# A change to a kernel

A Trainium2 kernel in raw Bass. Each change is traced through the code before it is run; then its result is given, and at the end why.

## The inputs

From the reference program:

~~~python
kernel_name = 'mk_vit_tower_postln_d1_tok_img768_r4_7d75a7'
~~~

The reference program's inputs, by name, type and shape:

~~~text
x: float32 [64, 3, 224, 224]
L0_tok_cls_token: float32 [1, 1, 192]
L0_tok_W: float32 [192, 6912]
L0_tok_b: float32 [192]
L0_attn_W_attn: float32 [192, 576]
L0_attn_b_attn: float32 [576]
L0_attn_W_proj: float32 [192, 192]
L0_attn_b_proj: float32 [192]
L0_ffn_ln1_g: float32 [192]
L0_ffn_ln1_b: float32 [192]
L0_ffn_qkv_w: float32 [576, 192]
L0_ffn_proj_w: float32 [192, 192]
L0_ffn_proj_b: float32 [192]
L0_ffn_ln2_g: float32 [192]
L0_ffn_ln2_b: float32 [192]
L0_ffn_gate_w: float32 [8, 192]
L0_ffn_gate_b: float32 [8]
L0_ffn_w1: float32 [8, 768, 192]
L0_ffn_b1: float32 [8, 768]
L0_ffn_w2: float32 [8, 192, 768]
L0_ffn_b2: float32 [8, 192]
~~~

## The kernel

This version passes the check below. Parts that the changes do not touch are left out, as marked.

~~~python
from contextlib import ExitStack
import numpy as np
import concourse.bass as bass
from concourse import mybir
F32 = mybir.dt.float32
I32 = mybir.dt.int32
ALU = mybir.AluOpType
ACT = mybir.ActivationFunctionType
AX_X = mybir.AxisListType.X
P = 128
BATCH, CHANNELS, SIDE = 64, 3, 224
IMGS = BATCH * CHANNELS
HALF = SIDE // 2
CROP = 192
FREQ = CROP // 2 + 1
PAIR = 2 * FREQ
BINS = 16
BIN = CROP * CROP // BINS
CHUNKS = BIN // 2 // P
DIM = 192
SEQ = BINS + 1
# ... lines 22 to 27 left out
TOKENS = BATCH * SEQ
HEADS, HEAD = 12, 16
KH = DIM // 2
HPH = HEADS // 2
# ... lines 32 to 35 left out
LANE = P // LANES
HS = HPH * SEQ
SCALE = HEAD ** -0.5
EXPERTS, HIDDEN, TOPK = 8, 768, 2
HT = HIDDEN // P
REST = DIM - P
W1_COLS = HIDDEN + HIDDEN // 2 + HT
TT = -(-TOKENS // P)
TPAD = TT * P
TC = 3 * P
NC = TT // 3
MT = TOKENS * TOPK // P + EXPERTS - 1
SHARE_T = TT - 1
TAIL = TOKENS - SHARE_T * P
def constants():
    y = np.arange(HALF)[:, None] + 0.5
    k = np.arange(FREQ)[None, :]
    angle = 2.0 * np.pi * ((2 * y * k) % (2 * SIDE)) / (2 * SIDE)
    dft = np.concatenate([np.cos(angle), np.sin(angle)], 1).astype(np.float32)
    gy, gx = np.meshgrid(np.arange(CROP), np.arange(CROP), indexing="ij")
    dist = np.sqrt((gx - CROP / 2.0) ** 2 + (gy - CROP / 2.0) ** 2).reshape(-1)
    order = np.argsort(dist, kind="stable")
    ky, kx = (gy - CROP // 2).reshape(-1)[order], (gx - CROP // 2).reshape(-1)[order]
    rec = (np.abs(kx) * FREQ + np.abs(ky)).reshape(BINS, BIN)
    sign = (ky * kx < 0).astype(np.int64).reshape(BINS, BIN)
    axis = ((ky == 0) | (kx == 0)).reshape(BINS, BIN)
    first = np.append(2 * np.arange(BIN // 2 - 1) + 1, 0)
    second = np.append(2 * np.arange(BIN // 2 - 1) + 2, BIN - 1)
    fits = (rec[:, first] == rec[:, second]) & ((sign[:, first] != sign[:, second]) | axis[:, first])
    pairs = np.argsort(~fits.all(0), kind="stable")
# ... lines 66 to 70 left out
    index[patch_bin, patch_pair] = RECORDS + np.arange(len(patch_bin))
    swap = np.where(fits, sign[:, first], 0)
    by_step = lambda a: a.reshape(BINS // 2, 2, CHUNKS, P).transpose(3, 0, 2, 1).reshape(P, 2 * BINS // 2 * CHUNKS)
    patch_index = np.zeros((2, PATCHES * P), np.int64)
    patch_swap = np.zeros((2, PATCHES * P), np.int64)
    for n, at in enumerate((first, second)):
        patch_index[n, :len(patch_bin)] = rec[patch_bin, at[patch_pair]]
        patch_swap[n, :len(patch_bin)] = sign[patch_bin, at[patch_pair]]
    by_patch = lambda a: a.reshape(2, PATCHES, P).transpose(2, 1, 0).reshape(P, 2 * PATCHES)
    rank_row = np.concatenate([by_step(index), by_patch(patch_index)], 1).astype(np.int32)
    swap = np.concatenate([by_step(swap), by_patch(patch_swap)], 1)
    swaps = np.stack([swap, 1 - swap], 1).astype(np.float32)
    rank = np.stack([first, second]).reshape(2, CHUNKS, P)
    pos = np.arange(SEQ)[:, None].astype(np.float32)
    div = np.exp(np.arange(0, DIM, 2).astype(np.float32) * (-np.log(10000.0) / DIM))
# ... lines 86 to 88 left out
    lane, key = np.arange(P) % LANE, np.arange(SEQ)
    causal = np.where((lane[:, None] >= key[None, :]) | (lane[:, None] >= SEQ), 0.0, -1e30).astype(np.float32)
    spread = (lane[:, None] == np.arange(HS)[None, :] % SEQ).astype(np.float32)
    own_v = (np.arange(HS)[:, None] // SEQ == np.arange(DIM)[None, :] // HEAD % HPH).astype(np.float32)
    n = np.arange(P)
    e = np.arange(EXPERTS)
    return {"dft": dft, "rank_row": np.ascontiguousarray(rank_row), "swaps": swaps, "rank": rank, "causal": causal, "spread": spread, "own_v": own_v, "identity": np.eye(P, dtype=np.float32),
            "ring_pos": pe[1:].reshape(BINS // 2, 2, 1, DIM).repeat(BATCH, 2).transpose(1, 2, 0, 3).reshape(
                P, BINS // 2, DIM),
# ... lines 98 to 103 stand in the diff
def at_least(eng, sem, n):
    if not (isinstance(n, int) and n <= 0):
        eng.wait_ge(sem, n)
def pipeline(eng, step, first, loops, end):
# ... lines 108 to 117 left out
GROUPS = IMGS // G_IMGS
# ... lines 119 to 125 left out
PIECES = 8
PIECE = FREQ // PIECES
STORES = 16 * (PIECES + 2)
Y_RING, FOLD_RING, A_RING, UV_RING, SS_RING = 4, 2, 4, 2, 2
# ... lines 130 to 133 left out
def spectrum(nc, ctx, sem, xh, table, dft_in, power, w_tok, wt, wt_in, load_constants):
    sb = lambda name, shape, dt=F32: ctx.enter_context(nc.sbuf_tensor(name, shape, dt))
    R = power[0:FREQ].rearrange("p u (k s b) -> p u k s b", s=2, b=BATCH)
    img = sb("img", [HALF, Y_RING, 2, G_IMGS * SIDE])
    fold = sb("fold", [HALF, FOLD_RING, 2, G_IMGS * SIDE])
    dft = sb("dft", [HALF, PAIR])
# ... lines 140 to 144 left out
    ps1 = ctx.enter_context(nc.psum_tensor("ps1", [P, 2, 2, 512], F32))
    ps2 = ctx.enter_context(nc.psum_tensor("ps2", [P, 2, 2, 512], F32))
# ... lines 147 to 161 left out
    def program_sync(sp):
        sp.dma_start(dft[:, :], dft_in).then_inc(dft_in_s, 16)
        sp.sem_inc(root_room, R_GROUPS)
        def load(g, j):
            at_least(sp, fold_done, g - Y_RING + 1)
            at_least(sp, odd_fold, g - Y_RING + 1)
            sp.dma_start(img[:, j % Y_RING, :, :].rearrange("p h n -> p h n"),
                         xh[:, :, bass.ds(g * G_IMGS * SIDE, G_IMGS * SIDE)].rearrange("h p n -> p h n")
                         ).then_inc(img_in[j % Y_RING], 16)
# ... lines 171 to 180 left out
        at = Y_RING
        for p in range(PASSES - 1):
# ... lines 183 to 187 left out
            at = min(first + PIECES, GROUPS)
# ... lines 189 to 292 left out
    def program_vector(dve):
# ... lines 294 to 305 left out
        def combine(u, j):
# ... lines 307 to 311 left out
            for part, op in ((0, ALU.subtract), (1, ALU.add)):
# ... lines 313 to 325 left out
def tokens_of_rings(nc, ctx, sem, rank_row, swaps, index_in, a, table, raw, wt, wt_in, x_all, spare, W, xT, spectrum_done):
    ps = W["psum"]
    sb = lambda name, shape, dt=F32: ctx.enter_context(nc.sbuf_tensor(name, shape, dt))
    RING, SCALED, SWAPPED = 6, 3, 3
# ... lines 330 to 335 left out
    tok = x_all[:, 0:BINS // 2, :]
    batchT = sb("batchT", [KH + 1, 2, 2, P])
    in_x = x_all.rearrange("p t e -> p (t e)")
# ... lines 339 to 342 left out
    ring_pos = W["z"].rearrange("p t e -> p (t e)")[:, 0:BINS // 2 * DIM].rearrange("p (q e) -> p q e", e=DIM)
    b_tok = sb("b_tok", [P, DIM])
    cls = sb("cls", [BATCH, DIM])
    cls_pos = sb("cls_pos", [BATCH, DIM])
    gathered = [sem(f"gathered{i}") for i in range(RING)]
# ... lines 348 to 356 left out
    PAIRS = BINS // 2
    STEPS = PAIRS * CHUNKS
    PATCH_AT = 2
    def by_pairs(eng, step):
        def pair(q, jq):
# ... lines 362 to 368 stand in the diff
                         (cls[:, :], a["cls"].to_broadcast([BATCH, DIM])),
                         (cls_pos[:, :], a["cls_pos"].to_broadcast([BATCH, DIM]))):
            sp.dma_start(dst, src).then_inc(adds_in, 16)
        for t in range(PATCHES):
# ... lines 373 to 375 left out
        ones = a["all_ones"].rearrange("(h p) n -> h (p n)", h=2)[:, 0:xT.shape[2]]
        sp.dma_start(xT[KH:KH + 1], ones[None, :, :]).then_inc(W["pads_set"], 16)
        sp.wait_ge(cls_set, 2)
        sp.dma_start(raw.rearrange("(b s) e -> b s e", s=SEQ)[:, 0, :], cls[:, :]).then_inc(cls_stored, 16)
    def store_tokens(sp):
        sp.wait_ge(tok_out, PAIRS)
# ... lines 382 to 384 left out
    def program_pool(pool):
        pool.wait_ge(index_in, 32)
        spectrum_done(pool)
        def patch_ends():
            for t in range(PATCHES):
                for e in range(2):
                    pool.indirect_dma_start(
                        out=ends(t)[:, e, :], out_offset=None, in_=table[0:RECORDS, :],
                        in_offset=bass.IndirectOffsetOnAxis(
                            ap=rank_row[:, 2 * STEPS + 2 * t + e, None], axis=0)).then_inc(ends_in[t], 16)
        def step(n, j):
# ... lines 396 to 401 left out
            for half in range(2):
                pool.indirect_dma_start(
                    out=rows[:, j % RING, half, :], out_offset=None,
                    in_=table[0:RECORDS if j < PLAIN else ROWS, :],
                    in_offset=bass.IndirectOffsetOnAxis(ap=rank_row[:, 2 * j + half, None], axis=0)
                ).then_inc(gathered[j % RING], 16)
        for n in range(STEPS):
            step(n, n)
    def by_position(buf, first, count):
        return buf[0:KH, :, 0:TOKENS].rearrange("p h (b s) -> p h s b", s=SEQ)[:, :, bass.ds(first, count), :]
    def lanes_at(first, count):
        return xT[0:KH].rearrange("p h (b s) -> p h s b", s=LANE)[:, :, bass.ds(first, count), :]
    def program_tensor(pe):
        pe.wait_ge(wt_in, 16 * CHANNELS)
        def turn(b, j):
# ... lines 417 to 424 left out
            for h in range(2):
                last = pe.transpose(ps[0:KH, 2, h * P:h * P + rows_of], source[:, h * KH:(h + 1) * KH],
                                    W["identity"][0:rows_of, 0:rows_of])
            last.then_inc(turned, 1)
        def project(b, j):
            pe.wait_ge(batch_set, b + 1)
            at_least(pe, q_out, b)
            at_least(pe, k_out, 2 * b)
            n = BATCH if isinstance(b, int) and b == 0 else P
            for t in range(4):
                for h in range(2):
                    last = pe.matmul(ps[0:KH, 3 + t // 2, t % 2 * P:t % 2 * P + n], W["wqk"][0:KH + h, h, t * KH:(t + 1) * KH],
                                     batchT[0:KH + h, j % 2, h, 0:n], start=(h == 0), stop=(h == 1))
            last.then_inc(batch_mm, 1)
        def step(n, j, pair):
            q, chunk = j // CHUNKS, j % CHUNKS
            if q == 0 and chunk == CLS_TURN_AT:
# ... lines 442 to 449 stand in the diff
            for c in range(CHANNELS):
                for s in range(2):
                    last = pe.matmul(ps[:, q % 2, 0:DIM],
                                     points[:, j % SWAPPED, c, s].rearrange("p h b -> p (h b)"), wt[:, c, s, chunk, :],
                                     start=(chunk == 0 and c == 0 and s == 0),
                                     stop=(chunk == CHUNKS - 1 and c == CHANNELS - 1 and s == 1))
# ... lines 456 to 462 stand in the diff
        def batch_copies(b, j):
            if isinstance(b, int) and b == 0:
                act.wait_ge(W["in"], W["in_n"])
            cls_batch = isinstance(b, int) and b == 0
            first, count = (0, 1) if cls_batch else (2 * b - 1, 2)
            n = count * BATCH
            act.wait_ge(turned, b + 1)
            part = ps[0:KH, 2, 0:2 * P].rearrange("p (h n) -> p h n", h=2)[:, :, 0:n]
            act.activation(lanes_at(first, count), part.rearrange("p h (s b) -> p h s b", b=BATCH), ACT.Copy)
            at_least(act, batch_mm, b)
            act.activation(batchT[0:KH, j % 2, :, 0:n], part, ACT.Copy).then_inc(batch_set, 1)
        def batch_q(b, j):
            cls_batch = isinstance(b, int) and b == 0
            first, count = (0, 1) if cls_batch else (2 * b - 1, 2)
            n = count * BATCH
            act.wait_ge(batch_mm, b + 1)
            part = ps[0:KH, 3, 0:2 * P].rearrange("p (h n) -> p h n", h=2)[:, :, 0:n]
            act.activation(by_position(q_all, first, count), part.rearrange("p h (s b) -> p h s b", b=BATCH), ACT.Copy
                           ).then_inc(q_out, 1)
        def scale_ends(t):
            act.wait_ge(ends_in[t], 32)
            at_least(act, patch_done, 2 * (t - 1))
            for e in range(2):
                act.activation(ends_scaled[:, t % 2, e, :].rearrange("p (c b) -> p c b", c=CHANNELS),
                               ends(t)[:, e, :].rearrange("p (c s b) -> p c s b", c=CHANNELS, s=2)[:, :, 1, :],
                               ACT.Identity, scale=swaps[:, 0, 2 * STEPS + 2 * t + e, None]).then_inc(ends_scaled_done, 1)
        def step(n, j, pair):
# ... lines 490 to 492 left out
            act.wait_ge(gathered[j % RING], n // RING * 32 + 32)
            at_least(act, points_done, n - SCALED + 1)
            for half in range(2):
                last = act.activation(scaled[:, j % SCALED, half, :].rearrange("p (c s b) -> p c s b", c=CHANNELS, s=2),
                                      rows[:, j % RING, half, :].rearrange("p (c s b) -> p c s b", c=CHANNELS, s=2
                                                                           )[:, :, ::-1, :], ACT.Identity,
# ... lines 499 to 512 stand in the diff
        dve.memset(batchT[KH:KH + 1, :, 1, :], 1.0).then_inc(cls_set, 1)
        dve.wait_ge(index_in, 32)
        dve.wait_ge(W["in"], W["in_n"])
        dve.wait_ge(adds_in, 64)
        dve.tensor_tensor(cls[:, :], cls[:, :], cls_pos[:, :], ALU.add).then_inc(cls_set, 1)
        dve.tensor_tensor(ring_pos[:, :, :], ring_pos[:, :, :], b_tok[:, None, :].to_broadcast([P, BINS // 2, DIM]),
                          ALU.add).then_inc(adds_set, 1)
        dve.wait_ge(adds_set, 1)
        def finish(q, j):
            dve.wait_ge(points_used, (q + 1) * CHUNKS)
            dve.tensor_tensor(tok[:, bass.ds(q, 1), :], ps[:, j % 2, None, 0:DIM], ring_pos[:, bass.ds(q, 1), :], ALU.add
                              ).then_inc(tok_out, 1)
        def batch_k(b, h):
            cls_batch = isinstance(b, int) and b == 0
            first, count = (0, 1) if cls_batch else (2 * b - 1, 2)
            n = count * BATCH
            dve.wait_ge(batch_mm, b + 1)
            part = ps[0:KH, 4, h * P:h * P + n].rearrange("p (s b) -> p s b", b=BATCH)
            dve.tensor_tensor(by_position(k_own[:, h], first, count),
                              part[:, None, :, :].to_broadcast([KH, HPH, count, BATCH]),
                              W["own"][:, :, None, None].to_broadcast([KH, HPH, count, BATCH]), ALU.mult).then_inc(k_out, 1)
        def join_ends(t):
            at_least(dve, patch_stored[t % 2], t // 2 * 16)
            for e in range(2):
                dve.wait_ge(ends_scaled_done, 2 * t + e + 1)
                dve.scalar_tensor_tensor(
                    out=patch[:, t % 2, :, e, :],
                    in0=ends(t)[:, e, :].rearrange("p (c s b) -> p c s b", c=CHANNELS, s=2)[:, :, 0, :],
                    scalar=swaps[:, 1, 2 * STEPS + 2 * t + e, None],
                    in1=ends_scaled[:, t % 2, e, :].rearrange("p (c b) -> p c b", c=CHANNELS),
                    op0=ALU.mult, op1=ALU.add).then_inc(patch_done, 1)
        def step(n, j, pair):
# ... lines 545 to 549 left out
            for half in range(2):
                kept = rows[:, j % RING, half, :].rearrange("p (d b) -> p d b", b=BATCH)
                other = scaled[:, j % SCALED, half, :].rearrange("p (d b) -> p d b", b=BATCH)
                last = dve.scalar_tensor_tensor(out=points[:, j % SWAPPED].rearrange("p c s h b -> p (c s) h b")[:, :, half, :],
                                                in0=kept, scalar=swaps[:, 1, bass.ds(2 * n + half, 1)], in1=other,
                                                op0=ALU.mult, op1=ALU.add)
            last.then_inc(points_done, 1)
            q, chunk = j // CHUNKS, j % CHUNKS
# ... lines 558 to 570 stand in the diff
        eng.wait_ge(turned, PAIRS + 1)
    return program_sync, program_pool, program_tensor, program_scalar, program_vector, done, store_tokens
class Chain:
    def __init__(self, eng, sem, per):
        self.eng, self.sem, self.per = eng, sem, per
# ... lines 576 to 584 left out
def attention_buffers(sb, space):
    sizes = [AUNITS // 2 * UI * DIM, 2 * 2 * DIM, 4 * 2 * HEADS * SEQ, 2 * LANES * P, 2 * 2 * DIM]
    at = [sum(sizes[:n]) for n in range(6)]
    v_half = lambda buf: buf.rearrange("p (u r g e) -> p u r g e", u=AUNITS // 2, g=2, r=LANES)
    return {
        "v_own": [v_half(space[0:HS, at[0]:at[1]]), v_half(sb("v_own", [HS, sizes[0]])[:])],
        "v": space[:, at[1]:at[2]].rearrange("p (r n) -> p r n", r=2),
        "s": space[:, at[2]:at[3]].rearrange("p (r h t) -> p r h t", r=4, t=SEQ),
        "pT": space[0:HS, at[3]:at[4]].rearrange("p (r n) -> p r n", r=2),
        "o": space[:, at[4]:at[5]].rearrange("p (r h d) -> p r h d", r=2, d=HEAD),
# ... lines 595 to 601 left out
def inverse_root(pool, W, var, sem, done_before):
    pool.tensor_scalar(var, var, EPS, None, ALU.add).then_inc(sem, 1)
    pool.wait_ge(sem, done_before + 1)
    pool.tensor_tensor(var, var, W["minus_half"][:, :, None].to_broadcast([P, var.shape[1], 1]), ALU.pow
# ... lines 606 to 614 left out
def normalise(dve, c, x, mv, out, powed, sem):
    dve.wait_ge(powed, 2 * (c + 1))
    for t in range(c * 3, c * 3 + 3):
        last = dve.tensor_scalar(out[:, t, :], x[:, t, :], mv[:, t, 0:1], mv[:, t, 1:2], ALU.subtract, ALU.mult)
    last.then_inc(sem, 1)
def attention(sem, name, W, B, layer, raw, x_all, ready):
    S = lambda n: sem(f"{name}_{n}")
# ... lines 622 to 643 left out
    def lane_parts(c):
        at, end = c * TC, min((c + 1) * TC, TOKENS)
# ... lines 646 to 652 left out
    def qk_complete(eng):
        if L1:
            eng.wait_ge(q_act, NC * 2)
            eng.wait_ge(k_dve, NC * 2)
# ... lines 657 to 673 left out
    def program_sync(sp):
        if not L1:
            ready(sp)
            for c in range(NC):
                full = min((c + 1) * 3, TOKENS // P)
                sp.dma_start(x_all[:, c * 3:full, :],
                             raw[c * TC:full * P, :].rearrange("(t p) e -> p t e", p=P)).then_inc(raw_in[c], 16)
            sp.dma_start(x_all[0:TAIL, TT - 1, :], raw[SHARE_T * P:TOKENS, :]).then_inc(raw_in[NC - 1], 16)
        else:
            sp.wait_ge(sc_mm, G)
            for e in range(EXPERTS):
                sp.dma_start(W["w1_buf"][:, e], W["w1"][:, e]).then_inc(W["w1_in"], 16)
    def program_pool(pool):
        pool.wait_ge(W["in"], W["in_n"])
        pool.wait_ge(W["fills_set"], 2)
        for c in range(NC if L1 else NC + 1):
# ... lines 690 to 695 left out
            if L1:
                pool.wait_ge(z_done, 3 * (c + 1))
                part = slice(c * 3, c * 3 + 3)
                pool.tensor_tensor(x_all[:, part, :], z[:, part, :], x_all[:, part, :], ALU.add).then_inc(twice, 1)
    def program_tensor(pe):
# ... lines 701 to 721 left out
        def project_v(u):
            if L1:
                pe.wait_ge(xT_done, 2 * min(NC, -(-(u + 1) * UT // TC)))
# ... lines 725 to 760 left out
        def values(u):
# ... lines 762 to 764 left out
            for g in range(2):
                for h in range(2):
                    for r in range(LANES):
                        at = (g * 2 + h) * P + r * LANE
# ... lines 769 to 780 left out
        def out_projection(t):
            if t == 0:
                pe.wait_ge(W["pads_set"], 17)
# ... lines 784 to 812 left out
        else:
            pe.wait_ge(W["pads_set"], 17)
# ... lines 815 to 875 left out
    def program_vector(dve):
        dve.wait_ge(W["in"], W["in_n"])
        def place_k(c):
            first, last_img = images_of(c)
            n = (last_img - first) * SEQ
            for h in range(2):
                dve.wait_ge(qk_mm, c * 4 + 3 + h)
                dve.tensor_tensor(k_own[:, h, :, first * SEQ:last_img * SEQ],
                                  psum[0:KH, QK_BANK[2 + h], None, 0:n].to_broadcast([KH, HPH, n]),
                                  W["own"][:, :, None].to_broadcast([KH, HPH, n]), ALU.mult).then_inc(k_dve, 1)
# ... lines 886 to 888 left out
        marks = 1 if L1 else 2
        def mask_and_max(u):
# ... lines 891 to 893 left out
            if not L1:
                dve.tensor_tensor(s[:, u % 4], scores, W["causal"][:, None, :].to_broadcast([P, 2 * HEADS, SEQ]), ALU.add
                                  ).then_inc(maxed, 1)
                dve.wait_ge(maxed, marks * u + 1)
                scores = s[:, u % 4]
            dve.tensor_reduce(mx[:, u, :], scores, AX_X, ALU.max).then_inc(maxed, 1)
            dve.wait_ge(maxed, marks * (u + 1))
            dve.tensor_tensor(s[:, u % 4], scores, mx[:, u, :, None].to_broadcast([P, 2 * HEADS, SEQ]), ALU.subtract
                              ).then_inc(less, 1)
        def sums(u):
            dve.wait_ge(exped, u + 1)
            dve.tensor_reduce(rs[:, u, :], s[:, u % 4], AX_X, ALU.add).then_inc(summed, 1)
            dve.wait_ge(summed, 2 * u + 1)
            dve.reciprocal(rs[:, u, :], rs[:, u, :]).then_inc(summed, 1)
        def share_out(u):
# ... lines 909 to 911 left out
            dve.tensor_tensor(o[:, u % 2], psum[:, VALUE_BANK, 0:2 * DIM].rearrange("p (h d) -> p h d", d=HEAD),
                              rs[:, u, :, None].to_broadcast([P, 2 * HEADS, HEAD]), ALU.mult).then_inc(o_done, 1)
        def place_v(u):
            dve.wait_ge(own_mm, u + 1)
            for r in range(0, LANES, 2):
                last = dve.tensor_tensor(v_own[u // (G // 2)][:, u % (G // 2), r:r + 2],
                                         psum[0:HS, OWN_BANK + r:OWN_BANK + r + 2, 0:2 * DIM].rearrange(
                                             "p r (g e) -> p r g e", g=2),
                                         W["own_v"][:, None, None, :].to_broadcast([HS, 2, 2, DIM]), ALU.mult)
            last.then_inc(v_done, 1)
        by_units([(1, mask_and_max), (2, sums), (1, place_v), (3, share_out)])
        for c in range(NC + 1 if L1 else NC + 2):
            if c < NC:
                if not L1:
                    dve.wait_ge(raw_in[c], 32 if c == NC - 1 else 16)
                for t in range(c * 3, c * 3 + 3):
                    dve.wait_ge(proj, t + 1)
                    dve.tensor_tensor(z[:, t, :], psum[:, OUT_BANK + t % 4, 0:DIM], x_all[:, t, :], ALU.add
# ... lines 930 to 932 left out
            if 1 <= c <= NC:
                normalise(dve, c - 1, z, mv, W["normed"] if L1 else x_all, pow1, normed)
                if not L1:
                    dve.wait_ge(normed, c)
                    statistics(dve, c - 1, x_all, B["st_next"], B["mv_next"], stat0)
            if not L1 and c >= 2:
                normalise(dve, c - 2, x_all, B["mv_next"], W["normed"], pow0, xin_done)
        dve.wait_ge(normed, NC)
    def done(eng):
        eng.wait_ge(normed, NC)
        if L1:
# ... lines 944 to 950 stand in the diff
    w2 = W["w2_buf"]
    rowin = sb("rowin", [P, 4, 2 * P])
    rowT = sb("rowT", [P, 2, 2, P])
# ... lines 954 to 956 left out
    back = W["back"]
# ... lines 958 to 960 left out
    topf = sb("topf", [P, TT, TOPK])
    e21 = sb("e21", [P, TT])
    den = sb("den", [P, TT])
    share = sb("share", [P, TT, TOPK])
    pick = sb("pick", [P, TOPK, TT, EXPERTS])
    cw = sb("cw", [P, TT, EXPERTS])
    cwT = sb("cwT", [EXPERTS, TPAD])
    both = sb("both", [P, TT + 1, EXPERTS])
    count = sb("count", [P, EXPERTS])
    over = sb("over", [P, EXPERTS, TT])
    tiles = sb("tiles", [P, EXPERTS])
    upto = sb("upto", [P, EXPERTS, EXPERTS])
    end = sb("end", [P, EXPERTS])
    start = sb("start", [P, EXPERTS])
    place = sb("place", [P, TT, EXPERTS])
# ... lines 976 to 981 stand in the diff
    st = sb("st", [P, TT, 6])
    mv = sb("mv", [P, TT, 2])
    psum = W["psum"]
    w2_in, route_mm, route, e_done, counted, slot_done = (
        S("w2_in"), S("route_mm"), S("route"), S("e_done"), S("counted"), S("slot"))
# ... lines 987 to 994 stand in the diff
    U = 4
    ROUTE_MARKS = 16
    HALVES = 2
    def tile_rows(t):
        return P if t < SHARE_T else TAIL
    def by_tiles(eng, parts):
        lags = max(lag for lag, _ in parts)
        def step(n, j):
            for lag, f in parts:
                if not isinstance(n, int) or lag <= n < MT + lag:
                    f(n - lag, (j - lag) % U)
        first = 2 * U
        pipeline(eng, step, first, [(first, MT, U)], MT + lags)
    def expert_of(i, engine):
        return nc.values_load(tile_expert[0:1, bass.ds(i, 1)], engines=[engine], min_val=0, max_val=EXPERTS - 1,
                              skip_runtime_bounds_check_because="the table is clamped to the last expert")
    def program_sync(sp):
        attention_done(sp)
# ... lines 1013 to 1027 stand in the diff
            full = min((c + 1) * 3, SHARE_T)
            sp.dma_start(flat[c * TC:full * P, :].rearrange("(t p) e -> p t e", p=P), normed[:, c * 3:full, :]
                         ).then_inc(out_done, 16)
        sp.dma_start(flat[SHARE_T * P:TOKENS, :], normed[0:TAIL, SHARE_T, :]).then_inc(out_done, 16)
        sp.wait_ge(out_done, 16 * (NC + 1))
    def program_pool(pool):
        pool.wait_ge(W["xs_set"], 16)
        pool.wait_ge(slot_done, 1)
        for t in range(TT):
            for k in range(TOPK):
# ... lines 1038 to 1052 stand in the diff
    def program_tensor(pe):
        attention_done(pe)
        pe.wait_ge(W["in"], W["in_n"])
        pe.wait_ge(counted, 1)
        pe.matmul(psum[:, 1, 0:(TT + 1) * EXPERTS], W["before"], both[:, :, :].rearrange("p t e -> p (t e)"),
                  start=True, stop=False)
        for ahead in range(TT):
            later = TT - ahead
            last = pe.matmul(psum[:, 1, (ahead + 1) * EXPERTS:(TT + 1) * EXPERTS].rearrange("p (t e) -> p t e", t=later),
                             W["all_ones"], both[:, ahead, None, :].to_broadcast([P, later, EXPERTS]),
# ... lines 1063 to 1065 left out
        for t in range(TT):
            last = pe.transpose(psum[0:EXPERTS, 3 + t // 4, t % 4 * P:(t % 4 + 1) * P], cw[:, t, :], W["identity"])
# ... lines 1068 to 1077 left out
        pe.wait_ge(rows_set, 1)
        def row_transposes(i, j):
            pe.wait_ge(row_in[j], i // 4 * 32 + 32)
            at_least(pe, rowT_done, 2 * i)
            pe.transpose(psum[:, 0, 0:P], rowin[:, j, 0:P], W["identity"])
            last = pe.transpose(psum[:, 0, P:2 * P], rowin[:, j, P:2 * P], W["identity"])
# ... lines 1084 to 1098 left out
        def results(i, j):
            e = expert_of(i, mybir.EngineType.PE)
            pe.wait_ge(g_done, 2 * (i + 1))
            at_least(pe, y_done, i - 1)
            for m in range(HT):
                last = pe.matmul(psum[:, 6 + j % 2, 0:DIM], hT[:, j % 2, m * P:(m + 1) * P],
                                 w2[:, bass.ds(e, 1), m, :].rearrange("p a n -> p (a n)"),
# ... lines 1106 to 1131 left out
    def program_vector(dve):
        attention_done(dve)
        dve.wait_ge(W["in"], W["in_n"])
        dve.memset(back[:, SHARE_T], 0.0).then_inc(rows_set, 1)
        c = Chain(dve, route, ROUTE_MARKS)
        c.begin(0)
        dve.wait_ge(W["logits_mm"], NC)
# ... lines 1139 to 1150 left out
        c.did(dve.tensor_copy(topf[:, :, :], topi[:, :, 0:TOPK]))
        c.wait()
        for k in range(TOPK):
            last = dve.tensor_tensor(pick[:, k], W["iota"][:, None, 0:EXPERTS].to_broadcast([P, TT, EXPERTS]),
                                     topf[:, :, k, None].to_broadcast([P, TT, EXPERTS]), ALU.is_equal)
        c.did(last)
        c.wait()
        c.did(dve.tensor_tensor(both[:, 0:TT, :], pick[:, 0], pick[:, 1], ALU.add))
        c.wait()
        dve.memset(both[:, TT, :], 0.0)
        dve.memset(both[TAIL:P, SHARE_T, :], 0.0).then_inc(counted, 1)
        dve.wait_ge(e_done, 1)
        c.did(dve.tensor_scalar(den[:, :], e21[:, :], 1.0, None, ALU.add))
# ... lines 1164 to 1166 left out
        c.did(dve.tensor_tensor(share[:, :, 1], e21[:, :], share[:, :, 0], ALU.mult))
# ... lines 1168 to 1170 left out
        c.did(dve.tensor_tensor(over[:, :, :], count[:, :, None].to_broadcast([P, EXPERTS, TT]),
                                W["multiples"][:, None, :].to_broadcast([P, EXPERTS, TT]), ALU.is_gt))
        c.wait()
        c.did(dve.tensor_reduce(tiles[:, :], over[:, :, :], AX_X, ALU.add))
        c.wait()
        c.did(dve.tensor_tensor(upto[:, :, :], tiles[:, None, :].to_broadcast([P, EXPERTS, EXPERTS]), W["not_past"],
                                ALU.mult))
        c.wait()
        c.did(dve.tensor_reduce(end[:, :], upto[:, :, :], AX_X, ALU.add))
        c.wait()
        dve.tensor_tensor(start[:, :], end[:, :], tiles[:, :], ALU.subtract).then_inc(sh, 1)
        dve.tensor_tensor(past[:, :, :], end[0:1, None, :].to_broadcast([1, MT, EXPERTS]),
                          W["iota"][0:1, 0:MT, None].to_broadcast([1, MT, EXPERTS]), ALU.is_le).then_inc(sh, 1)
        dve.wait_ge(sh, 2)
        dve.tensor_reduce(tile_f[:, :], past[:, :, :], AX_X, ALU.add).then_inc(sh, 1)
        dve.scalar_tensor_tensor(out=place[:, :, :], in0=start[:, None, :].to_broadcast([P, TT, EXPERTS]),
                                 scalar=float(P), in1=psum[:, 1, 0:TT * EXPERTS].rearrange("p (t e) -> p t e", t=TT),
                                 op0=ALU.mult, op1=ALU.add).then_inc(sh, 1)
        dve.wait_ge(sh, 4)
        dve.tensor_scalar(tile_f[:, :], tile_f[:, :], float(EXPERTS - 1), None, ALU.min).then_inc(sh, 1)
        for k in range(TOPK):
            dve.tensor_tensor(picked[:, k], pick[:, k], place[:, :, :], ALU.mult).then_inc(sh, 1)
        dve.wait_ge(sh, 5 + TOPK)
        dve.tensor_reduce(slot_f[:, :, :], picked[:, :, :, :], AX_X, ALU.add).then_inc(sh, 1)
        dve.wait_ge(sh, 6 + TOPK)
        c.did(dve.tensor_copy(slot[:, :, :], slot_f[:, :, :]))
        c.wait()
# ... lines 1198 to 1203 stand in the diff
        dve.wait_ge(sh, 6 + 2 * TOPK)
        dve.tensor_tensor(cw[:, :, :], picked[:, 0], picked[:, 1], ALU.add).then_inc(cw_set, 1)
        for t in range(TT):
            dve.wait_ge(b2_mm, t + 1)
            dve.tensor_tensor(x_all[:, t, :], psum[:, 6 + t % 2, 0:DIM], x_all[:, t, :], ALU.add).then_inc(biased, 1)
        dve.wait_ge(slot_done, 2)
        dve.wait_ge(W["w1_in"], 16 * EXPERTS)
        def place_w1(i, j):
            e = expert_of(i, mybir.EngineType.DVE)
            at_least(dve, g_done, 2 * (i - 1))
# ... lines 1214 to 1226 stand in the diff
                        dve.wait_ge(summed, t * TOPK + k + 1)
                statistics(dve, c, x_all, st, mv, stat)
            if c >= 1:
# ... lines 1230 to 1236 stand in the diff
def build(nc, a, out):
    dram = lambda name, rows, cols: nc.dram_tensor(name, (rows, cols), F32, kind="Internal").ap()
# ... lines 1239 to 1245 stand in the diff
        swaps = ctx.enter_context(nc.sbuf_tensor("swaps", list(a["swaps"].shape), F32))
        index_in, wt_in = sem("index_in"), sem("wt_in")
        power = ctx.enter_context(nc.sbuf_tensor("power", [P, R_BUFS, FREQ * 2 * BATCH], F32))
        again = power[:].rearrange("p u n -> p (u n)")
        K_SIZE = HEADS * TOKENS
        W1_SIZE, W2_SIZE = EXPERTS * W1_COLS, EXPERTS * HT * DIM
        WT_SIZE = CHANNELS * 2 * CHUNKS * DIM
        WT_AT = R_BUFS * FREQ * 2 * BATCH - WT_SIZE
        k_own = again[0:KH, 0:K_SIZE].rearrange("p (a h t) -> p a h t", a=2, t=TOKENS)
        wt = again[:, WT_AT:].rearrange("p (c s k e) -> p c s k e", c=CHANNELS, s=2, e=DIM)
        w1_buf = again[:, 0:W1_SIZE].rearrange("p (e n) -> p e n", e=EXPERTS)
# ... lines 1257 to 1265 stand in the diff
            src = a[source or name]
            loads.append((buf[:], src.to_broadcast(shape) if broadcast else src))
            return buf[:]
        shared = {}
        for name, shape in (("identity", [P, P]), ("own", [KH, HPH]), ("before", [P, P]), ("all_ones", [P, P]),
                            ("iota", [P, MT]), ("multiples", [P, TT]), ("not_past", [P, EXPERTS, EXPERTS]),
                            ("causal", [P, SEQ]), ("spread", [P, HS]), ("own_v", [HS, DIM])):
# ... lines 1273 to 1287 left out
        moe = dict(gate_b=constant("gate_b", [P, EXPERTS], broadcast=True), b2=constant("b2", [EXPERTS, DIM]),
                   g2_rows=constant("g2_rows", [P, 2]), be2_rows=constant("be2_rows", [P, 2]))
        def load_constants(sp):
            for dst, src in loads:
                sp.dma_start(dst, src).then_inc(loaded, 16)
        with ExitStack() as first:
            *spec, stored, root_done = spectrum(nc, first, sem, a["x"], table, a["dft"], power, a["w_tok"], wt, wt_in,
                                                load_constants)
        def spectrum_done(eng):
            eng.wait_ge(root_done, GROUPS)
            for s in stored[:-1]:
                eng.wait_ge(s, STORES)
            eng.wait_ge(stored[-1], 32)
        psum = ctx.enter_context(nc.psum_tensor("psum", [P, 8, 512], F32))
        minus_half = sb("minus_half", [P, 1])
        zeros = sb("zeros", [P, DIM])
        x_all = sb("x_all", [P, TT, DIM])
        tT_all = sb("tT", [P, 2, TPAD])
        xT, q = sb("xT", [KH + 1, 2, BATCH * LANE]), sb("q", [KH, 2, TPAD])
        shared.update(psum=psum, minus_half=minus_half[:, :], fills_set=fills_set, pads_set=pads_set,
                      tT=tT_all[0:KH], tT_all=tT_all[:], normed=sb("normed", [P, TT, DIM]),
                      z=sb("z", [P, TT, DIM]), xT=xT, q=q, k_own=k_own, q_out=sem("q_out"), k_out=sem("k_out"), logits_mm=sem("logits_mm"),
                      xin_done=sem("xin_done"), w1=a["w1"], w1_buf=w1_buf, w1_in=w1_in)
# ... lines 1311 to 1317 stand in the diff
        rings_done, store_tokens = rings[-2:]
        with ExitStack() as third:
            bufs = attention_buffers(lambda n, shape: third.enter_context(nc.sbuf_tensor(n, shape, F32)),
# ... lines 1321 to 1327 stand in the diff
            sp.dma_start(rank_row[:, :], a["rank_row"]).then_inc(index_in, 16)
            sp.dma_start(swaps[:, :, :], a["swaps"]).then_inc(index_in, 16)
            spec[0](sp)
            rings[0](sp)
            store_tokens(sp)
            att0[0](sp)
# ... lines 1334 to 1339 stand in the diff
        def _(pool):
            spec[1](pool)
            rings[1](pool)
            att0[1](pool)
            att0[-1](pool)
            att1[1](pool)
            moe_p[1](pool)
        @block.tensor
        def _(pe):
# ... lines 1349 to 1353 left out
            att1[2](pe)
            moe_p[2](pe)
        @block.scalar
        def _(act):
# ... lines 1358 to 1361 left out
            att0[-1](act)
            att1[3](act)
            moe_p[3](act)
        @block.vector
        def _(dve):
            spec[4](dve)
            spectrum_done(dve)
            dve.memset(zeros[:, :], 0.0).then_inc(fills_set, 1)
            dve.memset(minus_half[:, :], -0.5).then_inc(fills_set, 1)
            dve.memset(xT[0:KH].rearrange("p h (b s) -> p h b s", s=LANE)[:, :, :, SEQ:LANE], 0.0)
            dve.memset(q[:, :, TOKENS:TPAD], 0.0)
            dve.memset(x_all[TAIL:P, TT - 1, :], 0.0).then_inc(pads_set, 1)
            rings[4](dve)
            att0[4](dve)
            att0[-1](dve)
            att1[4](dve)
            moe_p[4](dve)
def kernel(**inputs):
# ... lines 1380 to 1382 left out
    x = np.roll(i["x"], (BATCH // 2, CHANNELS // 2), axis=(0, 1))
    x = x.transpose(2, 1, 0, 3).reshape(SIDE, IMGS, SIDE)
# ... lines 1385 to 1387 left out
    w_tok = i["L0_tok_W"].T.reshape(CHANNELS, BIN, DIM)[:, const.pop("rank")]
    w1 = i["L0_ffn_w1"].transpose(0, 2, 1)
    by_rows = lambda v: np.stack([v[:P], np.concatenate([v[P:], v[P:]])], 1)
    arrays = dict(
        const,
        x=np.stack([x[:HALF], x[:HALF - 1:-1]]).reshape(2, HALF, IMGS * SIDE),
        cls=i["L0_tok_cls_token"].reshape(1, DIM), w_tok=w_tok.transpose(3, 0, 1, 2, 4), b_tok=i["L0_tok_b"][None],
# ... lines 1395 to 1397 left out
        g1=i["L0_ffn_ln1_g"].reshape(2, KH).T, be1=i["L0_ffn_ln1_b"].reshape(2, KH).T,
        g2=i["L0_ffn_ln2_g"].reshape(2, KH).T, be2=i["L0_ffn_ln2_b"].reshape(2, KH).T,
        gate=i["L0_ffn_gate_w"].T, gate_b=i["L0_ffn_gate_b"][None],
        g2_rows=by_rows(i["L0_ffn_ln2_g"]), be2_rows=by_rows(i["L0_ffn_ln2_b"]),
        w1=np.concatenate([w1[:, :P], w1[:, P:].reshape(EXPERTS, REST, HT // 2, 2, P).transpose(0, 3, 1, 2, 4).reshape(
            EXPERTS, P, HIDDEN // 2), i["L0_ffn_b1"].reshape(EXPERTS, HT, P).transpose(0, 2, 1)], 2).transpose(1, 0, 2),
        w2=i["L0_ffn_w2"].transpose(0, 2, 1).reshape(EXPERTS * HT, P, DIM), b2=i["L0_ffn_b2"])
    nc = _bacc.Bacc("TRN2", target_bir_lowering=False, num_devices=1)
    feed, aps = {}, {}
    for n in INPUTS:
        v = np.ascontiguousarray(arrays[n])
        feed[f"in_{n}"] = v
        aps[n] = nc.dram_tensor(f"in_{n}", v.shape, mybir.dt.from_np(v.dtype), kind="ExternalInput").ap()
    out = nc.dram_tensor("out_0", (BATCH, SEQ, DIM), F32, kind="ExternalOutput").ap()
    build(nc, aps, out)
    return _run(nc, [feed], core_ids=[0]).results[0]["out_0"]
~~~

## The check

Each version is built for the chip and then run in the instruction-level simulator with its race detector on. The run must end, and the outputs must be finite and agree with the reference within bounds. A version can fail by a data race, a semaphore race, a deadlock, NaN or inf, wrong values, a read of memory that it has not written, or a refusal by the build. The simulator fills memory that was never written with NaN and refuses most reads of bytes that still belong to an earlier tile.

## Change 1, to the kernel above

~~~diff
--- before.py
+++ after.py
@@ -98,6 +98,9 @@
             "cls_pos": pe[None, 0],
             "own": (np.arange(KH)[:, None] // HEAD == np.arange(HPH)).astype(np.float32),
             "before": (n[:, None] < n[None, :]).astype(np.float32), "all_ones": np.ones((P, P), np.float32),
+            "spare_row": (TOPK * TPAD + np.arange(MT * P, dtype=np.int32)).reshape(P, MT),
+            "row_number": (np.arange(TOPK)[None, :, None] * TPAD + np.arange(TT)[None, None, :] * P
+                           + n[:, None, None]).astype(np.int32),
             "iota": np.tile(np.arange(MT, dtype=np.float32), (P, 1)),
             "multiples": np.tile(P * np.arange(TT, dtype=np.float32), (P, 1)),
             "not_past": np.tile((e[None, :] <= e[:, None]).astype(np.float32), (P, 1, 1))}
@@ -362,7 +365,7 @@
             for chunk in range(CHUNKS):
                 step(q * CHUNKS + chunk, jq * CHUNKS + chunk, q)
         pipeline(eng, pair, 2, [(2, PAIRS, 2)], PAIRS)
-    FINISH_AT, TURN_AT, COPY_AT, PROJECT_AT, K_AT, Q_AT, CLS_TURN_AT = 2, 3, 0, 1, 4, 7, 4
+    FINISH_AT, TURN_AT, COPY_AT, PROJECT_AT, K_AT, Q_AT, CLS_TURN_AT = 2, 3, 5, 6, 7, 8, 3
     def program_sync(sp):
         spectrum_done(sp)
         for dst, src in ((ring_pos[:, :, :], a["ring_pos"]), (b_tok[:, :], a["b_tok"].to_broadcast([P, DIM])),
@@ -442,8 +445,8 @@
                 turn(0, 0)
             if q >= 1 and chunk == TURN_AT:
                 turn(pair, q)
-            if q >= 1 and chunk == PROJECT_AT:
-                project(pair - 1, q - 1)
+            if chunk == PROJECT_AT:
+                project(pair, q)
             if chunk == 0:
                 at_least(pe, tok_out, pair - 1)
             pe.wait_ge(points_done, n + 1)
@@ -456,7 +459,6 @@
             last.then_inc(points_used, 1)
         for n in range(STEPS):
             step(n, n, n // CHUNKS)
-        project(PAIRS - 1, PAIRS - 1)
         turn(PAIRS, PAIRS)
         project(PAIRS, PAIRS)
     def program_scalar(act):
@@ -499,14 +501,12 @@
                                       scale=swaps[:, 0, bass.ds(2 * n + half, 1)])
             last.then_inc(scaled_done, 1)
             q, chunk = j // CHUNKS, j % CHUNKS
-            if q >= 1 and chunk == COPY_AT:
-                batch_copies(pair - 1, q - 1)
-            if q >= 1 and chunk == Q_AT:
-                batch_q(pair - 1, q - 1)
+            if chunk == COPY_AT:
+                batch_copies(pair, q)
+            if chunk == Q_AT:
+                batch_q(pair, q)
         act.wait_ge(index_in, 32)
         by_pairs(act, step)
-        batch_copies(PAIRS - 1, PAIRS - 1)
-        batch_q(PAIRS - 1, PAIRS - 1)
         batch_copies(PAIRS, PAIRS)
         batch_q(PAIRS, PAIRS)
     def program_vector(dve):
@@ -558,13 +558,12 @@
             if q >= 1 and chunk == FINISH_AT:
                 finish(pair - 1, q - 1)
             for h in range(2):
-                if q >= 1 and chunk == K_AT + h:
-                    batch_k(pair - 1, h)
+                if chunk == K_AT + h:
+                    batch_k(pair, h)
         by_pairs(dve, step)
         finish(PAIRS - 1, PAIRS - 1)
-        for b in (PAIRS - 1, PAIRS):
-            for h in range(2):
-                batch_k(b, h)
+        for h in range(2):
+            batch_k(PAIRS, h)
     def done(eng):
         eng.wait_ge(cls_stored, 16)
         eng.wait_ge(tok_stored, 32)
@@ -944,7 +943,7 @@
             eng.wait_ge(tT_done, 2 * NC)
             eng.wait_ge(twice, NC)
     return program_sync, program_pool, program_tensor, program_scalar, program_vector, done
-def experts(nc, ctx, sem, W, x_all, xs, ys, out, attention_done):
+def experts(nc, ctx, sem, W, x_all, xs, marks, results, out, attention_done):
     sb = lambda n, shape, dt=F32: ctx.enter_context(nc.sbuf_tensor(f"moe_{n}", shape, dt))
     S = lambda n: sem(f"moe_{n}")
     w1, normed = W["w1_buf"], W["normed"]
@@ -976,6 +975,9 @@
     picked = sb("picked", [P, TOPK, TT, EXPERTS])
     slot_f = sb("slot_f", [P, TOPK, TT])
     slot = sb("slot", [P, TOPK, TT], I32)
+    in_tiles, mark_f = [sb(n, [P, TOPK, TT]) for n in ("in_tiles", "mark_f")]
+    reached = sb("reached", [P, TOPK, TT, MT])
+    mark_at = sb("mark_at", [P, TOPK, TT], I32)
     past = sb("past", [1, MT, EXPERTS])
     tile_f = sb("tile_f", [1, MT])
     tile_expert = sb("tile_expert", [1, MT], I32)
@@ -987,8 +989,11 @@
     sent, row_in, x_tr, rowT_done, w1_set, h_mm, g_done, y_mm, y_done = (
         S("sent"), [S(f"row_in{i}") for i in range(4)], S("x_tr"), S("rowT"), S("w1_set"), S("h_mm"), S("g_done"),
         S("y_mm"), S("y"))
-    y_stored = [S(f"y_stored{i}") for i in range(4)]
-    gathered = [S(f"gathered{t}") for t in range(TT)]
+    mark = sb("mark", [P, TOPK, TT], I32)
+    mark_now = sb("mark_now", [P, MT], I32)
+    y_sent = [S(f"y_sent{i}") for i in range(4)]
+    marked, mark_set, mark_in, placed = S("marked"), S("mark_set"), S("mark_in"), S("placed")
+    back_in = [S(f"back_in{c}") for c in range(NC)]
     cw_set, cw_tr, cwT_done, b2_mm, biased = S("cw_set"), S("cw_tr"), S("cwT"), S("b2_mm"), S("biased")
     rows_set, summed, stat, powed, final, out_done = (
         S("rows_set"), S("summed"), S("stat"), S("pow"), S("final"), S("out"))
@@ -1013,15 +1018,28 @@
         for e in range(0, EXPERTS, 2):
             sp.dma_start(w2[:, e:e + 2], W["w2"][e * HT:(e + 2) * HT].rearrange("(e m) p n -> p e m n", m=HT)
                          ).then_inc(w2_in, 16)
+        sp.dma_start(mark[:, :, :], W["row_number"]).then_inc(mark_set, 16)
         sp.wait_ge(sent, 16 * TOPK * TT)
         def load(i, j):
             at_least(sp, x_tr, i - 3)
             sp.dma_start(rowin[:, j, 0:DIM], xs[bass.ds(i * P, P), :]).then_inc(row_in[j], 16)
             sp.dma_start(rowin[:, j, DIM:2 * P], xs[bass.ds(i * P, P), P:DIM]).then_inc(row_in[j], 16)
-        def store(i, j):
-            sp.wait_ge(y_done, i + 1)
-            sp.dma_start(ys[bass.ds(i * P, P), :], y[:, j, :]).then_inc(y_stored[j], 16)
-        by_tiles(sp, [(0, load), (3, store)])
+        for i in range(8):
+            load(i, i % 4)
+        sp.wait_ge(marked, 16 * TOPK * TT)
+        sp.dma_start(mark_now[:, :], marks.rearrange("(p i) c -> p (i c)", p=P)).then_inc(mark_in, 16)
+        for i in range(8, MT):
+            load(i, i % 4)
+        for j in range(4):
+            sp.wait_ge(y_sent[j], 16 * (MT // 4))
+        for c in range(NC):
+            full = min((c + 1) * 3, SHARE_T)
+            for k in range(TOPK):
+                at = k * TPAD
+                sp.dma_start(back[:, c * 3:full, k, :],
+                             results[at + c * TC:at + full * P, :].rearrange("(t p) e -> p t e", p=P)).then_inc(back_in[c], 16)
+                if c == NC - 1:
+                    sp.dma_start(back[0:TAIL, SHARE_T, k, :], results[at + SHARE_T * P:at + TOKENS, :]).then_inc(back_in[c], 16)
         flat = out.rearrange("b s e -> (b s) e")
         for c in range(NC):
             sp.wait_ge(final, c + 1)
@@ -1038,15 +1056,19 @@
                 n = tile_rows(t)
                 pool.indirect_dma_start(out=xs, out_offset=bass.IndirectOffsetOnAxis(ap=slot[0:n, k, t, None], axis=0),
                                         in_=normed[0:n, t, :], in_offset=None).then_inc(sent, 16)
-        for j in range(4):
-            pool.wait_ge(y_stored[j], 16 * (MT // 4))
-        pool.wait_ge(rows_set, 1)
+        pool.wait_ge(W["marks_clear"], 16)
+        pool.wait_ge(mark_set, 16)
+        pool.wait_ge(placed, 6)
         for t in range(TT):
             for k in range(TOPK):
                 n = tile_rows(t)
-                pool.indirect_dma_start(out=back[0:n, t, k, :], out_offset=None, in_=ys,
-                                        in_offset=bass.IndirectOffsetOnAxis(ap=slot[0:n, k, t, None], axis=0)
-                                        ).then_inc(gathered[t], 16)
+                pool.indirect_dma_start(out=marks, out_offset=bass.IndirectOffsetOnAxis(ap=mark_at[0:n, k, t, None], axis=0),
+                                        in_=mark[0:n, k, t, None], in_offset=None).then_inc(marked, 16)
+        pool.wait_ge(mark_in, 16)
+        for i in range(MT):
+            pool.wait_ge(y_done, i + 1)
+            pool.indirect_dma_start(out=results, out_offset=bass.IndirectOffsetOnAxis(
+                ap=mark_now[:, i, None], axis=0), in_=y[:, i % 4, :], in_offset=None).then_inc(y_sent[i % 4], 16)
         for c in range(NC):
             pool.wait_ge(stat, 2 * (c + 1))
             inverse_root(pool, W, mv[:, c * 3:c * 3 + 3, 1:2], powed, 2 * c)
@@ -1198,6 +1220,18 @@
         dve.sem_inc(slot_done, 1)
         dve.tensor_copy(tile_expert[:, :], tile_f[:, :]).then_inc(slot_done, 1)
         c.end()
+        dve.tensor_scalar(in_tiles[:, :, :], slot_f[:, :, :], 1.0 / P, None, ALU.mult).then_inc(placed, 1)
+        dve.tensor_scalar(mark_f[:, :, :], slot_f[:, :, :], float(MT), float(MT * P - 1), ALU.mult, ALU.add).then_inc(placed, 1)
+        dve.wait_ge(placed, 2)
+        dve.tensor_tensor(reached[:, :, :, :], W["iota"][:, None, None, :].to_broadcast([P, TOPK, TT, MT]),
+                          in_tiles[:, :, :, None].to_broadcast([P, TOPK, TT, MT]), ALU.is_le).then_inc(placed, 1)
+        dve.wait_ge(placed, 3)
+        dve.tensor_reduce(in_tiles[:, :, :], reached[:, :, :, :], AX_X, ALU.add).then_inc(placed, 1)
+        dve.wait_ge(placed, 4)
+        dve.scalar_tensor_tensor(out=mark_f[:, :, :], in0=in_tiles[:, :, :], scalar=-float(MT * P - 1), in1=mark_f[:, :, :],
+                                 op0=ALU.mult, op1=ALU.add).then_inc(placed, 1)
+        dve.wait_ge(placed, 5)
+        dve.tensor_copy(mark_at[:, :, :], mark_f[:, :, :]).then_inc(placed, 1)
         for k in range(TOPK):
             dve.tensor_tensor(picked[:, k], pick[:, k], share[:, :, k, None].to_broadcast([P, TT, EXPERTS]),
                               ALU.mult).then_inc(sh, 1)
@@ -1214,13 +1248,13 @@
             dve.tensor_copy(w1_now[:, j % 2, None, :], w1[:, bass.ds(e, 1), :]).then_inc(w1_set, 1)
         def copy_y(i, j):
             dve.wait_ge(y_mm, i + 1)
-            at_least(dve, y_stored[j], i // 4 * 16)
+            at_least(dve, y_sent[j], i // 4 * 16)
             dve.tensor_copy(y[:, j, :], psum[:, 6 + j % 2, 0:DIM]).then_inc(y_done, 1)
         by_tiles(dve, [(0, place_w1), (2, copy_y)])
         for c in range(NC + 1):
             if c < NC:
+                dve.wait_ge(back_in[c], 16 * TOPK * (2 if c == NC - 1 else 1))
                 for t in range(c * 3, c * 3 + 3):
-                    dve.wait_ge(gathered[t], 16 * TOPK)
                     for k in range(TOPK):
                         dve.scalar_tensor_tensor(out=x_all[:, t, :], in0=back[:, t, k, :], scalar=share[:, t, k:k + 1],
                                                  in1=x_all[:, t, :], op0=ALU.mult, op1=ALU.add).then_inc(summed, 1)
@@ -1230,7 +1264,7 @@
                 normalise(dve, c - 1, x_all, mv, normed, powed, final)
     sh = S("sh")
     return program_sync, program_pool, program_tensor, program_scalar, program_vector
-INPUTS = ["dft", "rank_row", "swaps", "ring_pos", "cls_pos", "causal", "spread", "own_v", "identity", "own", "before", "all_ones", "iota",
+INPUTS = ["dft", "rank_row", "swaps", "ring_pos", "cls_pos", "causal", "spread", "own_v", "identity", "own", "before", "all_ones", "iota", "row_number", "spare_row",
           "multiples", "not_past", "x", "cls", "w_tok", "b_tok",
           "wqk0", "wv0", "bqk0", "bv0", "wp0", "bp0", "wqk1", "wv1", "wp1", "bp1",
           "g1", "be1", "g2", "be2", "gate", "gate_b", "w1", "w2", "b2", "g2_rows", "be2_rows"]
@@ -1239,7 +1273,8 @@
     table = dram("power_table", ROWS, RECORD)
     raw = dram("ring_tokens", TOKENS, DIM)
     xs = dram("expert_inputs", MT * P, DIM)
-    ys = dram("expert_outputs", MT * P, DIM)
+    marks = nc.dram_tensor("expert_marks", (MT * P, 1), I32, kind="Internal").ap()
+    results = dram("expert_results", TOPK * TPAD + MT * P, DIM)
     with ExitStack() as ctx:
         sem = lambda name: ctx.enter_context(nc.semaphore(name))
         rank_row = ctx.enter_context(nc.sbuf_tensor("rank_row", list(a["rank_row"].shape), I32))
@@ -1257,9 +1292,9 @@
         w2_buf = again[:, K_SIZE:K_SIZE + W2_SIZE].rearrange("p (e m n) -> p e m n", e=EXPERTS, m=HT)
         back = again[:, W1_SIZE:W1_SIZE + TT * TOPK * DIM].rearrange("p (t k e) -> p t k e", t=TT, k=TOPK)
         sb = lambda n, shape, dt=F32: ctx.enter_context(nc.sbuf_tensor(n, shape, dt))
-        fills_set, pads_set, loaded, xs_set, w1_in = (
+        fills_set, pads_set, loaded, xs_set, w1_in, marks_clear = (
             sem("fills_set"), sem("pads_set"), sem("loaded"), sem("xs_set"),
-            sem("w1_in"))
+            sem("w1_in"), sem("marks_clear"))
         loads = []
         def constant(name, shape, *, source=None, broadcast=False):
             buf = sb(f"c_{name}", shape)
@@ -1311,7 +1346,7 @@
         shared["in"], shared["in_n"] = loaded, 16 * len(loads)
         for w in layers + [moe]:
             w.update(shared)
-        moe.update(w2=a["w2"], w2_buf=w2_buf, back=back, xs_set=xs_set)
+        moe.update(w2=a["w2"], w2_buf=w2_buf, back=back, xs_set=xs_set, marks_clear=marks_clear, row_number=a["row_number"])
         with ExitStack() as second:
             rings = tokens_of_rings(nc, second, sem, rank_row, swaps, index_in, a, table, raw, wt, wt_in, x_all, again[:, K_SIZE:WT_AT], layers[0], xT,
                                     spectrum_done)
@@ -1321,7 +1356,7 @@
                                      again[:, K_SIZE:])
         att0 = attention(sem, "a0", layers[0], bufs, 0, raw, x_all, rings_done)
         att1 = attention(sem, "a1", layers[1], bufs, 1, raw, x_all, att0[-1])
-        moe_p = experts(nc, ctx, sem, moe, x_all, xs, ys, out, att1[-1])
+        moe_p = experts(nc, ctx, sem, moe, x_all, xs, marks, results, out, att1[-1])
         block = ctx.enter_context(nc.Block())
         @block.sync
         def _(sp):
@@ -1334,6 +1369,7 @@
             sp.wait_ge(fills_set, 1)
             sp.dma_start(xs.rearrange("(t p) e -> p t e", p=P), zeros[:, None, :].to_broadcast([P, MT, DIM])
                          ).then_inc(xs_set, 16)
+            sp.dma_start(marks.rearrange("(p i) c -> p (i c)", p=P), a["spare_row"]).then_inc(marks_clear, 16)
             att1[0](sp)
             moe_p[0](sp)
         @block.gpsimd
~~~

### Trace

1. The hunks in order.
- `constants`: adds `spare_row` [128, 24] and `row_number` [128, 2, 9], both int32.
- Token phase: new chunk positions for the class-token turn, copy, project, K and Q; PE, ACT and DVE now handle batch `pair` inside pair `pair`; the trailing project, copy, Q and K calls for `PAIRS - 1` go (banks 2, 3, 4; `turned`, `batch_set`, `batch_mm`, `q_out`, `k_out`).
- `experts`: takes `marks, results`; adds six small SBUF tensors; swaps `y_stored`/`gathered` for `y_sent`, `marked`, `mark_set`, `mark_in`, `placed`, `back_in`.
- SP: loads `mark`, unrolls the row loads, reads `marks`, then fills `back` by plain DMAs.
- Pool: scatters marks, then scatters `y` into `results`; its wait on `rows_set` goes.
- DVE: computes `mark_at`; `copy_y` waits `y_sent`; the final sum waits `back_in`.
- `INPUTS` and `build`: DRAM `marks` and `results`, semaphore `marks_clear`, initial fill of `marks`.

2. Constants. CHUNKS = 2304/2/128 = 9, so chunks are 0 to 8. TOKENS = 1088, TT = 9, TPAD = 1152, MT = 17 + 7 = 24, NC = 3, SHARE_T = 8, TAIL = 64. `K_AT + h` is 7 and 8 and Q_AT is 8, so no scheduled call falls past the last chunk.

3. Token phase, pair 0. PE at chunk 3 runs `turn(0, 0)`. ACT at the end of chunk 5 runs `batch_copies(0)`: waits `W["in"]`, `turned` 1, then `batch_set` 1. PE at chunk 6 waits `batch_set` 1 and gives `batch_mm` 1. DVE at 7 and 8 and ACT at 8 wait `batch_mm` 1. Could PE read `wqk` before it is loaded, now that project comes earlier? PE's wait on `batch_set` follows ACT's wait on `W["in"]`, so the load is ordered. DVE waits the same constants before `by_pairs`, which covers `W["own"]`.

4. Can the new positions form a cycle? Pair 3: DVE at chunk 2 runs `finish(2)`, needing `points_used` 27, which is PE's work of pair 2. PE at chunk 3 runs `turn(3)`. ACT at chunk 5 needs `points_done` for n - 2, which is chunk 3. PE at chunk 6 needs `batch_set` 4 from ACT's chunk 5, plus `q_out` 3 and `k_out` 6 from the end of pair 2. DVE's chunk 7 and ACT's chunk 8 need project(3), which PE issues before its own chunk 6 matmuls. Each wait points to an earlier chunk, or to the same chunk on an engine already past it. No cycle.

5. Buffers and banks. `batchT[j % 2]`: `batch_copies(b)` waits `batch_mm` b, so project(b - 1) has finished. Parity agrees: PE uses q, ACT uses `jq` with a loop step of two. Banks 3 and 4 are rewritten after `q_out` b and `k_out` 2b. Bank 2: `turn(b)` follows project(b - 1) on PE, which waited for `batch_set` b, so the readers of turn b - 1 are complete. At the end PE runs turn(8) and project(8), ACT copies(8) and q(8), DVE K(8); batches 0 to 7 are inside the loop, so each of the nine occurs once. Static batch 0 lies in the unrolled part because `pipeline(eng, pair, 2, ...)` has 2 leading trips. Some waits inside `turn` are left out, but the above orders do not need them.

6. Index arithmetic. For slot s with i = s // 128, `reached` counts m <= s/128 over 0 to 23, giving i + 1. `mark_f` starts as 24s + 3071, then subtracts 3071(i + 1): 24s - 3071i. With s = 128i + p this is 24p + i. For i = 0, p = 5: 120. For s = 3071, i = 23: 73704 - 70633 = 3071, the last entry. Values stay below 2^24 and 1/128 is exact, so the int32 copy is exact. `mark_now` reads `marks` as "(p i)", hence `mark_now[p, i]` is the mark of slot 128i + p. This matches `y[:, i % 4, :]`.

7. DVE chain. `slot_f` is complete after `sh` 6 + TOPK. `in_tiles` and `mark_f` give `placed` 1 and 2, waited at 2; `reached` 3, waited; the reduction overwrites `in_tiles` only after 3; the combine waits 4; the copy waits 5 and gives 6. The Trainium skill warns (VectorE page) that a same-engine read after write needs a semaphore; each dependent pair has one. Pool waits 6. Operands are in SBUF, fp32 except the int32 `mark_at`, with at most three free dimensions; the reduction writes [128, 2, 9]. Legal in form.

8. Marks in DRAM. Who writes the entries first? SP fills all 3072 from `spare_row` under `marks_clear`; Pool waits 16 before its scatter, and also `mark_set` 16 and `placed` 6. SP waits `marked` 16*18 = 288 before reading `mark_now`, and Pool waits `mark_in` 16. The 18 scatters have no order between them; real slots are distinct and pad rows are cut by `n = 64`, so no entry is written twice. Unmarked slots keep 2304 + index, up to 5375, and `results` has 5376 rows. Indices within one `y` scatter are distinct, which the Trainium skill's DMA page requires.

9. Does SP's split at eight loads deadlock? Load 7 needs `x_tr` 4, that is transposes of tiles 0 to 3. `copy_y(4)` is the first wait on `y_sent`, needing tile 0 scattered. Pool reaches that after `mark_in`, which needs load 7 issued and the marks. Tiles 0 to 3 need no `y_sent`: `results(3)` waits `y_done` 2 and `copy_y(3)` has a zero threshold. So load 7 proceeds, marks are read, Pool scatters tile 0, and `copy_y(4)` goes on. `load(8)` comes after the mark read, so a stalled PE cannot block it. Middle trip: `copy_y(12)` waits `y_sent[0]` 48, three scatters. Last: `y_sent[3]` reaches 96 = 16*6.

10. The removed wait on `rows_set`. DVE clears `back[:, SHARE_T]`, and SP later writes its rows 0 to 63. PE still has `pe.wait_ge(rows_set, 1)` before its transposes. SP waits for all `y_sent`, which follow `y_done`, which follow PE's results after that wait. The order holds by completions, not by issue.

11. Back loads. c = 0: rows 0 to 383 for each k, 32 counts. c = 2: tiles 6 and 7 plus the 64-row tail for each k, 64 counts; DVE waits 16*2*2 = 64. Each real (k, t, p) is marked once, so each row of `results` read was written; rows 1088 to 1151 are not read. `back` occupies 9264 to 12720 of `again`, clear of `w1_buf` (0 to 9264) and of `w2_buf` from 13056. The former `k_own` there is finished after attention.

12. Names and resources. PE's nested `def results` is local to `program_tensor`, so SP and Pool see the DRAM argument. `W["row_number"]` and `W["marks_clear"]` are put in `moe`. Semaphores: 13 removed, 12 added. SBUF grows by 72*4 + 1728 + 96 = 2112 bytes per partition; the total cannot be formed since many allocations are left out.

13. Weighing. No step found a fault. The riskiest new access is SP's write of `back[0:TAIL, SHARE_T]` over DVE's memset; `pe.wait_ge(rows_set, 1)` followed by `y_done` and `y_sent` closes it. The unproved remainder is the SBUF total and the left-out lines. The forecast is a pass.

Verdict before the run: it passes the check (chance of passing: 85 in 100).

### Result

The version passed the check. It also gave the right result on a Trainium2 chip.

## Why change 1 passed

A near version failed with a data race:

~~~text
RaceCondition: Single-core race (core 0)
WRITE(expert_results) without proper synchronization with prior op WRITE(expert_results) that updates moe_y_sent3 to 32, but this WRITE only waited on moe_y_sent3 >= 16. Both are SDMA packets (numbered per (queue, engine) ring, over the whole run, in the order their producers registered them): prior is packets on SWDGE queue 0 (qPoolDynamic) engines 8,9,10,11,12,13,14,15 (#195 on engine 0); current is packets on SWDGE queue 0 (qPoolDynamic) engines 8,9,10,11,12,13,14,15 (#198 on engine 0): the two DMAs spray these bytes over their engines differently (or the simulator does not know which engin [cut]
[cut]
~~~

From that version to this one (the hunks that bear on the fault; 3 others are left out):

~~~diff
--- before.py
+++ after.py
@@ -99,5 +99,6 @@
             "own": (np.arange(KH)[:, None] // HEAD == np.arange(HPH)).astype(np.float32),
             "before": (n[:, None] < n[None, :]).astype(np.float32), "all_ones": np.ones((P, P), np.float32),
-            "row_number": (1 + np.arange(TOPK)[None, :, None] * TPAD + np.arange(TT)[None, None, :] * P
+            "spare_row": (TOPK * TPAD + np.arange(MT * P, dtype=np.int32)).reshape(P, MT),
+            "row_number": (np.arange(TOPK)[None, :, None] * TPAD + np.arange(TT)[None, None, :] * P
                            + n[:, None, None]).astype(np.int32),
             "iota": np.tile(np.arange(MT, dtype=np.float32), (P, 1)),
@@ -1274,5 +1275,5 @@
     xs = dram("expert_inputs", MT * P, DIM)
     marks = nc.dram_tensor("expert_marks", (MT * P, 1), I32, kind="Internal").ap()
-    results = dram("expert_results", 1 + TOPK * TPAD, DIM)
+    results = dram("expert_results", TOPK * TPAD + MT * P, DIM)
     with ExitStack() as ctx:
         sem = lambda name: ctx.enter_context(nc.semaphore(name))
@@ -1370,5 +1370,5 @@
             sp.dma_start(xs.rearrange("(t p) e -> p t e", p=P), zeros[:, None, :].to_broadcast([P, MT, DIM])
                          ).then_inc(xs_set, 16)
-            sp.dma_start(marks.rearrange("(p i) c -> p (i c)", p=P), no_rows[:, :]).then_inc(marks_clear, 16)
+            sp.dma_start(marks.rearrange("(p i) c -> p (i c)", p=P), a["spare_row"]).then_inc(marks_clear, 16)
             att1[0](sp)
             moe_p[0](sp)
@@ -1403,5 +1403,4 @@
             spec[4](dve)
             spectrum_done(dve)
-            dve.memset(no_rows[:, :], 0)
             dve.memset(zeros[:, :], 0.0).then_inc(fills_set, 1)
             dve.memset(minus_half[:, :], -0.5).then_inc(fills_set, 1)
~~~

The place that could most easily have broken is the 24 Pool scatters of `y` into `results`. Nothing orders neighbouring ones: each waits only `y_done`, and `copy_y` refills a `y` slot once the scatter four tiles earlier has landed. So no row may be named by two scatters fewer than four tiles apart.

Real rows come from `row_number`, at most 2303, each marked once. Unmarked entries keep `spare_row`: 2304 + 24p + i, distinct for every slot, ending at 5375 in a table of `TOPK * TPAD + MT * P` = 5376 rows.

The near version filled `marks` from `no_rows`, which `dve.memset(no_rows[:, :], 0)` made zero, and began real rows at 1. Every unmarked slot of every tile therefore wrote row 0. The message names two Pool writes of `expert_results`: the prior raises `moe_y_sent3` to 32, which is tile 7; the later one knew only 16, so it is likely tile 8, 9 or 10. Waiting for that slot's earlier scatter does not order tile 7.

The rule comes from the message, and the Trainium skill's DMA page agrees: two DMA writes of the same bytes are not ordered by being on the same queue. The spare rows remove the overlap instead of adding a wait.

The trace in hindsight. Step 8 decided it, incompletely: it gives spare rows up to 5375 but argues distinctness only "within one `y` scatter". The danger was between the `y` scatters, which no step asks about; step 11's once-marked real rows cover half of that.

Step 13 calls `back[0:TAIL, SHARE_T]` "the riskiest new access"; the near run puts it in `results`.

Step 4 is false: "needs `points_done` for n - 2, which is chunk 3". The count n - 2 is met by step n - 3, so chunk 2; the absence of a cycle stands.

The pass settles the open SBUF total of step 12 and, for the simulated run, the left-out waits of step 5.

To carry over. When unused slots of several unordered scatter DMAs are sent to a dump area, check that no row is named by two of the DMAs, not only that indices are unique within each.
